# A change to a kernel

A Trainium2 kernel in raw Bass. Each change is traced through the code before it is run; then its result is given, and at the end why.

## The inputs

From the reference program:

~~~python
kernel_name = 'mk_decoder_preln_d1_seqx_r4_fce3a7'
~~~

The reference program's inputs, by name, type and shape:

~~~text
x: float32 [4, 512, 512]
ctx_1024: float32 [4, 512, 256]
L0_attn_g_norm: float32 [512]
L0_attn_Wq: float32 [512, 2048]
L0_attn_Wkv: float32 [512, 256]
L0_attn_Wout: float32 [2048, 512]
L0_attn_g_out: float32 [512]
L0_xattn_in_proj_w: float32 [512, 256]
L0_xattn_conv_w: float32 [512, 4]
L0_xattn_conv_b: float32 [512]
L0_xattn_x_proj_w: float32 [48, 512]
L0_xattn_dt_proj_w: float32 [512, 16]
L0_xattn_dt_proj_b: float32 [512]
L0_xattn_A_log: float32 [512, 16]
L0_xattn_D: float32 [512]
L0_ffn_gate_weight: float32 [32, 512]
L0_ffn_gate_up_proj: float32 [32, 384, 512]
L0_ffn_down_proj: float32 [32, 512, 192]
L0_ffn_layer_alpha: float32 []
~~~

## The kernel

This version passes the check below. Parts that the changes do not touch are left out, as marked.

~~~python
from contextlib import ExitStack
import numpy as np
import concourse.bass as bass
from concourse import mybir
F32 = mybir.dt.float32
F32R = mybir.dt.float32r
I32 = mybir.dt.int32
U32 = mybir.dt.uint32
ALU = mybir.AluOpType
ACT = mybir.ActivationFunctionType
AX = mybir.AxisListType.X
P = 128
NB, T, D = 4, 512, 512
TT, KT = T // P, D // P
H, DH = 16, 128
G = H // 4
GROUP = 4 * DH
DM, DI, DS, DC, DR = 256, 512, 16, 4, 16
ET, MT = DI // P, DM // P
XD = DR + 2 * DS
NE, INTER, TOPK, TAU = 32, 192, 8, 0.05
NTOK = NB * T
# ... lines 23 to 28 left out
SENT = TT * TOPK * 16
# ... lines 30 to 48 left out
C_BLK = C_TOK + NB * TT
# ... lines 50 to 54 left out
MAX_BLK = (NTOK * TOPK // P + MIN_BLK * NE + QUAD - 1) // QUAD * QUAD
# ... lines 56 to 75 left out
def constants():
# ... lines 77 to 83 left out
    c[:, C_TOK:C_BLK] = p[:, None] + P * np.arange(NB * TT)[None, :]
# ... lines 85 to 91 left out
def decoder_layer(nc, a):
    ctx = ExitStack()
    with ctx:
# ... lines 95 to 108 left out
        bc_dram = dram("bc_dram", [NB, 2 * DS, T])
        wq_dram = dram("wq_dram", [G, P, 2, KT, GROUP])
# ... lines 111 to 126 left out
        xn_hi, xn_lo = sb("xn_hi", [P, KT, T], F32R), sb("xn_lo", [P, KT, T], F32R)
        k_t = sb("k_t", [P, T])
        k_hi, k_lo = sb("k_hi", [P, T], F32R), sb("k_lo", [P, T], F32R)
        q_s = sb("q_s", [P, TT, 4, DH])
        q_two = sb("q_two", [P, 2, T])
        q_t = q_two[:, 0, :]
        q_hi, q_lo = sb("q_hi", [P, 3, T], F32R), sb("q_lo", [P, 3, T], F32R)
        probs = sb("probs", [P, KT, T])
        delta = sb("delta", [P, ET, T])
        du = sb("du", [P, ET, T])
        decay = sb("decay", [P, ET * (T + DC - 1)])
        x_pad = decay[:, :].rearrange("p (e t) -> p e t", e=ET)
        dA = decay[:, 0:ET * T]
        dA3 = dA.rearrange("p (e t) -> p e t", e=ET)
        dbu = sb("dbu", [P, ET, T])
        b_bc = sb("b_bc", [P, 2, T])
        c_bc = sb("c_bc", [P, 2, T])
        v_aug = sb("v_aug", [P, TT, DH + 1])
        o_s = sb("o_s", [P, TT, DH])
        k_n = o_s
        x_dbl = sb("x_dbl", [XD, T])
        junk = sb("junk", [P, 8, DH], mybir.dt.bfloat16)
        wout = sb("wout", [P, 4, D])
# ... lines 150 to 155 stand in the diff
        g_norm = sb("g_norm", [P, KT])
        g_out = sb("g_out", [P, D])
        conv_w = sb("conv_w", [P, ET, DC])
        conv_b = sb("conv_b", [P, ET])
        dt_b = sb("dt_b", [P, ET])
        d_skip = sb("d_skip", [P, ET])
        neg_a = sb("neg_a", [P, DS, ET])
        alpha = sb("alpha", [P, 1])
        norm = probs
        x_first = q_s[:].rearrange("p t j d -> p t (j d)")
        ctx_t, w_in = q_two[:], xf[:, 0:MT, :]
        wq_raw = o_t[:].rearrange("p h t -> p (h t)").rearrange("p (k n) -> p k n", k=KT)
        wkv_raw = b_bc[:].rearrange("p i t -> p (i t)").rearrange("p (k n) -> p k n", k=KT)
        raw_of = lambda g: wq_raw[:, :, g * GROUP:(g + 1) * GROUP]
        wq_hi = [wq[:, 0], wout[:].bitcast(F32R), x_sb[:].bitcast(F32R), y[:].bitcast(F32R)]
        wq_lo = [wq[:, 1]] + [raw_of(g).bitcast(F32R) for g in range(1, G)]
        y_end, o_c, end_s = o_t[:, 4:8, :], o_t[:, 8:12, :], o_t[:, 12:16, :]
# ... lines 173 to 186 left out
        r = {n: o_t[:].rearrange("p h t -> p (h t)")[:, 12 * T + i * TT * NE:12 * T + (i + 1) * TT * NE].rearrange("p (t e) -> p t e", t=TT)
# ... lines 188 to 207 left out
        rem_i, rem_f = sb("rem_i", [P, 1], I32), sb("rem_f", [P, 1])
        step_f, past_f, at_f = sb("step_f", [P, NE]), sb("past_f", [P, 2, NE]), sb("at_f", [P, 2])
        cols_f = sb("cols_f", [P, 6])
        tab = sb("tab", [P, T_LAST + 1], I32)
        blocks = sb("blocks", [1, 6 * P], I32)
        S = {n: sem(n) for n in """
            conv_in const_in small_in w_in_sb raw_in0 raw_in1 raw_in2 raw_in3 x_in xfirst_in ctx_in bc_written bc_in0 bc_in1 wkv_in wq_out0 wq_out1 wq_out2 wq_out3 wq_in0 wq_in1 wout_in0 wout_in1 wout_in2 wout_in3 x2_out
            inp_ps xT_ps kv_ps kT_ps qp_ps qT_ps s_ps pv_ps oT_ps xd_ps dt_ps wout_used op_ps yT_ps fT_ps lg_ps rank_ps
            neg_a_ok act_step rs_ln rs_seed xpad_ok tap_ok skip_ok xnT_ok ksq_ok v_ok kT_ok wqhi_ok wkvhi_ok u_ok xd_ok dt_ev sp_e sp_ln qss_ok qT_ok
            exp_ok dA_ok oT_ok oc_ok sz_ok fT_ok rexp_ok
            dve_step bn_ok ag_ok nw lnb_ok ln_x pad_ok wqlo_ok wkvlo_ok xlo_ok klo_ok qlo_ok conv_ok kn_ok q_ok scan_ok bc_free o_ok on_ok x1_ok zr_ok ys_ok x2_ok xf_ok dbu_ok den_ok du_ok y_ok chain
            lgs_ok act_ok slot_ok
            lists_in xf_out sent sent0 sent1 sent2 sent3 sent4 sent5 sent6 sent7
            w_in0 w_in1 get_in0 get_in1 get_in2 get_in3 add_in0 add_in1 add_in2 add_in3 blk_in0 blk_in1 blk_in2 blk_in3
# ... lines 222 to 228 stand in the diff
        def wait_apart(eng, semaphore, value):
            if isinstance(value, int):
                eng.wait_ge(semaphore, value)
                return
            count = eng.to_reg(value)
            eng.wait_ge(S["w_in_sb"], 16 * N_W)
            eng.wait_ge(semaphore, count)
        def wq_stored(eng):
            for g in range(G):
                eng.wait_ge(S[f"wq_out{g}"], 2 * 16)
        def more_blocks(eng, e):
            return eng.value_load(tab[0:1, bass.ds(e + T_MORE, 1)], min_val=MIN_BLK - 1, max_val=EXP_BLK - 1)
        def each_row(eng, row):
            for b in range(NB):
                row(b, row_places(b, b == NB - 1), b == NB - 1)
# ... lines 244 to 250 left out
        def _(sp):
# ... lines 252 to 254 left out
            def load_first(r):
                sp.dma_start(x_first, a["x"][bass.ds(r * T, T), :].rearrange("(t p) d -> p t d", p=P)).then_inc(S["xfirst_in"], 16)
            def load(dst, src):
                sp.dma_start(dst, src).then_inc(S["w_in_sb"], 16)
# ... lines 259 to 262 left out
            for g in range(G):
# ... lines 264 to 267 left out
            def load_x(r):
                sp.dma_start(x_sb[:], a["x"][bass.ds(r * T, T), :].rearrange("(t p) d -> p t d", p=P)).then_inc(S["x_in"], 16)
# ... lines 270 to 278 left out
            def load_bc(r, n):
                i = n % 2
                wait_apart(sp, S["bc_free"], r * DS + n)
                for dst, row in ((b_bc, n), (c_bc, DS + n)):
                    src = bc_dram[bass.ds(r, 1), row:row + 1, :].rearrange("o n t -> (o n t)")
                    sp.dma_start(dst[:, i, :], src.partition_broadcast(P)).then_inc(S[f"bc_in{i}"], 16)
# ... lines 285 to 296 left out
            def start_heads(r, b):
                for n in range(2, 6):
                    load_bc(r, n)
                if b is not None:
                    wait_apart(sp, S["x2_ok"], b * TT + TT)
                    sp.dma_start(out[bass.ds(b * T, T), :].rearrange("(t p) d -> p t d", p=P), x_sb[:]).then_inc(S["x2_out"], 16)
# ... lines 303 to 313 left out
            def store_xf(b):
                wait_apart(sp, S["xf_ok"], b * TT + TT)
                sp.dma_start(xf_dram[bass.ds(b * T, T), :].rearrange("(t p) d -> p t d", p=P), xf[:]).then_inc(S["xf_out"], 16)
            def row(b, at, last):
# ... lines 318 to 328 left out
                for h in range(4, H):
                    if h in (8, 11):
                        load_bc(b, 14 if h == 8 else 15)
                    sp.wait_ge(S["wout_used"], b * (H - 1) + (h - 3))
                    load_wout(h)
                if last:
                    wait_apart(sp, S["x2_ok"], b * TT + TT)
                    sp.dma_start(out[bass.ds(b * T, T), :].rearrange("(t p) d -> p t d", p=P), x_sb[:]).then_inc(S["x2_out"], 16)
# ... lines 337 to 355 left out
            sp.wait_ge(S["sent"], (NB - 1) * SENT)
            def load_quad(q, early=False):
                for r in range(QUAD):
                    if early and r % MIN_BLK == 0:
                        sp.wait_ge(S[f"sent{(q * QUAD + r) // MIN_BLK}"], TT * 16)
                    row = list_row(q, r)
                    first = early and q == 0
                    if not first:
                        wait_apart(sp, S[f"blk_in{r}"], q * 16)
                    load_get(q, r, row)
                    if first:
                        load_add(r, row)
                    elif not early or q * QUAD + r - 6 >= QUAD:
# ... lines 369 to 373 left out
            for q in range(TOPK * MIN_BLK // QUAD):
                load_quad(q, True)
            with sp.Fori(TOPK * MIN_BLK // QUAD, last_quad + 2) as q:
# ... lines 377 to 384 left out
            sp.wait_ge(S["x2_out"], NB * 16)
            sp.wait_ge(S["xf_out"], NB * 16)
        @block.tensor
        def _(pe):
            def transpose(out, src):
                return pe.transpose(out, src, ident)
            def norm_transposes(r, first, ks):
                pe.wait_ge(S["ln_x"], r * TT + TT)
                if first:
                    pe.wait_ge(S["tap_ok"], r * ET + ET)
                else:
                    pe.wait_ge(S["qT_ok"], r * H)
                    pe.wait_ge(S["qlo_ok"], r * G * 3)
                for k in ks:
                    if k >= 2 and not first:
# ... lines 400 to 403 left out
            def scan_input(r, first, e):
                pe.wait_ge(S["ctx_in"], r * 32 + 32)
                if not first and e < 2:
# ... lines 407 to 412 left out
            def keys_values(r, first):
                pe.wait_ge(S["xlo_ok"], r * KT + KT)
                pe.wait_ge(S["wkvlo_ok"], 1)
                if first:
                    pe.wait_ge(S["xd_ok"], r + 1)
                else:
                    pe.wait_ge(S["oT_ok"], r * H)
                    pe.wait_ge(S["slot_ok"], r - 1)
                for t in range(TT):
                    tile = slice(t * P, (t + 1) * P)
                    dst = bank_t[t // 2][:, (t % 2) * 2 * DH:(t % 2 + 1) * 2 * DH]
                    for k in range(KT):
                        pe.matmul(dst, xn_hi[:, k, tile], wkv_hi[:, k, :], start=(k == 0), stop=False)
                        pe.matmul(dst, xn_hi[:, k, tile], wkv_lo[:, k, :], start=False, stop=False)
                        mm = pe.matmul(dst, xn_lo[:, k, tile], wkv_hi[:, k, :], start=False, stop=(k == KT - 1))
                    mm.then_inc(S["kv_ps"], 1)
            def scan_params(r, first):
                if not first:
# ... lines 431 to 433 left out
                for e in range(ET):
                    mm = pe.matmul(bank_t[1][0:XD, :], w_x[:, e, :], state[:, e, :], start=(e == 0), stop=(e == ET - 1))
                mm.then_inc(S["xd_ps"], 1)
            def deltas(r, first):
                pe.wait_ge(S["xd_ok"], r + 1)
                if first:
# ... lines 440 to 456 left out
            def first_queries(r, first, ts):
                pe.wait_ge(S["xlo_ok"], r * KT + KT)
                pe.wait_ge(S["wqlo_ok"], SPLIT_ORDER.index(0) + 1)
                for t in ts:
                    if first and t >= 2:
                        pe.wait_ge(S["q_ok"], r * H * 4 + (t - 1) * 4)
                    elif t >= 2:
                        pe.wait_ge(S["dt_ev"], r * ET + ET)
                    elif first:
                        pe.wait_ge(S["dt_ev"], r * ET + ET)
                    q_piece(r * G, t)
# ... lines 468 to 474 left out
            def q_transposes(r, group, j):
                pe.wait_ge(S["q_ok"], r * H * 4 + group * 16 + 16)
                pe.wait_ge(S["qT_ok"], r * H + group * 4 + j)
                pe.wait_ge(S["qlo_ok"], r * G * 3 + group * 3 + j // 2)
# ... lines 479 to 482 left out
            def scores(r, h, group, j):
                if j == 0:
                    pe.wait_ge(S["qT_ok"], r * H + h + 1)
                else:
                    pe.wait_ge(S["klo_ok"], r + 1)
                    pe.wait_ge(S["qlo_ok"], r * G * 3 + group * 3 + j)
# ... lines 489 to 511 left out
            def next_queries(r, group, t):
                pe.wait_ge(S["q_ok"], r * H * 4 + group * 16 + (t + 3) * 4)
                pe.wait_ge(S["qT_ok"], r * H + group * 4 + 4)
                pe.wait_ge(S["qlo_ok"], r * G * 3 + group * 3 + 3)
                q_piece(r * G + group + 1, t)
# ... lines 517 to 619 left out
            def out_proj(b, h, ts=T_ORDER):
                pe.wait_ge(S["oT_ok"], b * H + h + 1)
                pe.wait_ge(S[f"wout_in{h % 4}"], b * G * 16 + (h // 4 * 16 + 16))
# ... lines 623 to 626 left out
                if h < H - 1 and ts[-1] == T_ORDER[-1]:
                    mm.then_inc(S["wout_used"], 1)
# ... lines 629 to 652 left out
            def ranks(b):
                pe.wait_ge(S["act_ok"], b + 1)
                pe.matmul(bank_t[0][:, 0:TT * NE], tri, r["act"], start=True, stop=False)
                pe.matmul(bank_t[0][:, 0:TT * NE], ones, carry[:].unsqueeze(1).to_broadcast([P, TT, NE]), start=False, stop=False)
                for t in range(TT - 1):
                    mm = pe.matmul(bank_t[0][:, (t + 1) * NE:TT * NE], ones, r["act"][:, t:t + 1, :].to_broadcast([P, TT - 1 - t, NE]),
# ... lines 659 to 671 left out
            def row(b, at, last):
# ... lines 673 to 678 left out
                for h in range(H):
# ... lines 680 to 684 left out
                    elif h == 4:
                        norm_transposes(b + 1, False, range(2, KT))
                    elif h == 6:
                        keys_values(b + 1, False)
                    elif h == 7:
                        first_queries(b + 1, False, range(2))
                    elif h == 9:
                        scan_input(b + 1, False, 0)
                        scan_input(b + 1, False, 1)
                    elif h == 10:
                        scan_input(b + 1, False, 2)
                        scan_input(b + 1, False, 3)
                    elif h == 12:
                        scan_params(b + 1, False)
                        deltas(b + 1, False)
                    elif h == 13:
# ... lines 701 to 712 left out
            pe.wait_ge(S["carry_ok"], NB)
# ... lines 714 to 769 left out
            first = expert_of(0, 0)
            pe.reg_mov(e_now, first)
            pe.reg_mov(e_next, expert_of(0, 1))
            xt(0, 0)
            gate_up(0, first, 0)
# ... lines 775 to 781 left out
        def _(act):
# ... lines 783 to 792 left out
            act.preload_act_table_set(EXP_SET)
            def norm_transposed(r, ks=range(KT)):
                for k in ks:
                    act.wait_ge(S["xT_ps"], r * KT + k + 1)
                    act.activation(xn_hi[:, k, :], bank_xT(r, k)[:], ACT.Identity, scale=g_norm[:, k:k + 1]).then_inc(S["xnT_ok"], 1)
            def scan_input(r, es=range(ET)):
                act.wait_ge(S["scan_ok"], r * H)
                for e in es:
                    act.wait_ge(S["inp_ps"], r * ET + e + 1)
                    act.activation(x_pad[:, e, DC - 1:], bank_q[e % 2][:], ACT.Copy).then_inc(S["xpad_ok"], 1)
                    act.wait_ge(S["pad_ok"], r + 1)
                    act.activation(dbu[:, e, DC - 1:], bank_q[e % 2][:, 0:T - DC + 1], ACT.Copy, scale=conv_w[:, e, 0:1]).then_inc(S["tap_ok"], 1)
            def first_norm(r):
                act.wait_ge(S["lnb_ok"], r + 1)
# ... lines 807 to 813 stand in the diff
                for e in range(ET):
                    act.wait_ge(S["conv_ok"], r * ET * (DC - 1) + e // 2 * 2 * (DC - 1) + 2 * (DC - 2) + e % 2 + 1)
                    act.activation(state[:, e, :], dbu[:, e, :], ACT.Silu, bias=conv_b[:, e:e + 1]).then_inc(S["u_ok"], 1)
                act.preload_act_table_set(EXP_SET)
            def keys_values(r, at):
                act.wait_ge(S["nw"], at.job("k") * 2)
                for t in range(TT):
                    act.wait_ge(S["kv_ps"], r * TT + (t // 2 * 2 + 2))
                    act.activation(junk[:, t, :], bank_t[t // 2][:, (t % 2) * 2 * DH:(t % 2) * 2 * DH + DH], ACT.Square,
                                   accum_out=rs_in[:, t:t + 1]).then_inc(S["ksq_ok"], 1)
                act.wait_ge(S["ksq_ok"], r * TT + TT)
                rs_seed(at.job("k"), rs_in[:, 0:TT], 1 / SCALE, EPS_L2 / SCALE)
                for half in range(2):
                    act.activation(v_aug[:, 2 * half:2 * half + 2, 0:DH], bank_t[half][:, :].rearrange("p (t n) -> p t n", t=2)[:, :, DH:],
# ... lines 828 to 831 left out
            def scan_params(r):
                def both(e):
                    act.wait_ge(S["dt_ps"], r * ET + e + 1)
                    act.activation(dbu[:, e, :], bank_q[e % 2][:], ACT.Abs, bias=dt_b[:, e:e + 1]).then_inc(S["act_step"], 1)
                    act.activation(delta[:, e, :], bank_q[e % 2][:], ACT.Relu, bias=dt_b[:, e:e + 1]).then_inc(S["dt_ev"], 1)
                def powers(i):
                    act.wait_ge(S["act_step"], r * ET + 2 * i + 3)
                    act.activation(dA3[:, 2 * i:2 * i + 2, :], dbu[:, 2 * i:2 * i + 2, :], ACT.Exp, scale=-1.0).then_inc(S["sp_e"], 1)
                def logs(i):
                    act.wait_ge(S["sp_e"], r * 2 + i + 1)
                    act.activation(du[:, 2 * i:2 * i + 2, :], dA3[:, 2 * i:2 * i + 2, :], ACT.Ln, bias=1.0).then_inc(S["sp_ln"], 1)
# ... lines 843 to 875 left out
            def q_transposed(r, group, j):
                for i in (j, j + 1):
                    act.wait_ge(S["qT_ps"], r * H + group * 4 + i + 1)
# ... lines 879 to 887 left out
            def decays(r, n):
                act.wait_ge(S["scan_ok"], r * DS + n)
# ... lines 890 to 895 left out
            def next_squares(r, group, t, at):
                name = f"g{group + 1}{'ab'[t // 2]}"
                before = at.job({"g1a": "q1", "g1b": "g1a", "g2a": "g1b", "g2b": "g2a", "g3a": "g2b", "g3b": "g3a"}[name])
                q_squares(r, group * 4 + 4 + t, t, at.job(name), before)
            def next_scaled(r, group, t, at):
                q_scaled(r, group * 4 + 4, t, at.job(f"g{group + 1}{'ab'[t // 2]}"))
# ... lines 902 to 930 left out
            def empty_lists(i):
                n = (NE + 1) // 3
                act.dma_start(lists.rearrange("(e p j) c -> p e (j c)", p=P, j=PADS)[:, i * n:i * n + n],
                              a["const"][:, C_ALL:].unsqueeze(1).to_broadcast([P, n, PADS * LIST_COLS])).then_inc(S["lists_in"], 16)
# ... lines 935 to 1038 left out
            def last_group(row):
                if isinstance(row, int) and row == 0:
                    empty_lists(2)
                for h in range(12, H - 1):
                    exps_divide(row, h)
                    if h == 12:
                        act.wait_ge(S["carry_ok"], row)
# ... lines 1046 to 1060 left out
            for dst, src in ((g_norm[:], a["g_norm"]), (w_x[:], a["w_x_t"].rearrange("(e p) k -> p e k", p=P)), (neg_a[:], a["a_log"]),
                             (dt_b[:], a["dt_b"]), (d_skip[:], a["d_skip"]), (w_dt[:], a["w_dt_t"])):
                act.dma_start(dst, src).then_inc(S["small_in"], 16)
# ... lines 1064 to 1096 left out
            def row(b, at, last):
# ... lines 1098 to 1103 left out
                if last:
                    act.wait_ge(S["qp_ps"], NB * H)
                    load_expert(0)
                    load_expert(1)
                    for n in range(13, DS):
# ... lines 1109 to 1193 left out
        def _(dve):
            chain = S["chain"]
            def newton(job, dst, w=4):
                dve.wait_ge(S["rs_seed"], job * 3 + 3)
                dve.scalar_tensor_tensor(out=rs_t[:, 0:w], in0=rs_x[:, 0:w], scalar=-0.5, in1=rs_yy[:, 0:w], op0=ALU.mult, op1=ALU.mult).then_inc(S["nw"], 1)
                dve.wait_ge(S["nw"], job * 2 + 1)
                dve.scalar_tensor_tensor(out=dst[:, 0:w], in0=rs_t[:, 0:w], scalar=1.5, in1=rs_y[:, 0:w], op0=ALU.add, op1=ALU.mult).then_inc(S["nw"], 1)
# ... lines 1201 to 1211 left out
            def apply(t, dst, src):
                return dve.tensor_scalar(dst, src, mv[:, t, 0:1], rs_n[:, t:t + 1], ALU.subtract, ALU.mult)
            dve.memset(v_aug[:, :, DH:], 1.0).then_inc(S["bc_free"], 1)
# ... lines 1215 to 1227 left out
            def first_norms(r, at):
# ... lines 1229 to 1231 left out
                dve.scalar_tensor_tensor(out=ln_bias[:], in0=mv[:, :, 0], scalar=-1.0, in1=rs_n[:], op0=ALU.mult, op1=ALU.mult).then_inc(S["lnb_ok"], 1)
            def pads(r, link):
                link(dve.memset(x_pad[:, :, 0:DC - 1], 0.0))
                dve.memset(dbu[:, :, 0:DC - 1], 0.0).then_inc(S["pad_ok"], 1)
            def convolution(r):
                for pair in range(ET // 2):
                    for c in range(1, DC):
                        for e in (2 * pair, 2 * pair + 1):
# ... lines 1240 to 1244 left out
                            dve.scalar_tensor_tensor(out=dbu[:, e, :], in0=x_pad[:, e, c:c + T], scalar=conv_w[:, e, c:c + 1], in1=dbu[:, e, :],
                                                     op0=ALU.mult, op1=ALU.add).then_inc(S["conv_ok"], 1)
# ... lines 1247 to 1249 left out
            def norm_lo(r, ks=range(KT)):
                for k in ks:
                    dve.wait_ge(S["xnT_ok"], r * KT + k + 1)
                    dve.scalar_tensor_tensor(out=xn_lo[:, k, :], in0=bank_xT(r, k)[:], scalar=g_norm[:, k:k + 1], in1=xn_hi[:, k, :].bitcast(F32),
                                             op0=ALU.mult, op1=ALU.subtract).then_inc(S["xlo_ok"], 1)
# ... lines 1255 to 1257 left out
            def q_rest(r, group, heads=(2, 3)):
                for i in heads:
                    dve.wait_ge(S["qT_ok"], r * H + group * 4 + i + 1)
                    dve.tensor_tensor(q_lo[:, i - 1, :], bank_qT[i][:], q_hi[:, i - 1, :].bitcast(F32), ALU.subtract).then_inc(S["qlo_ok"], 1)
            def keys(r, at):
                newton(at.job("k"), rs_r)
                for half in range(2):
                    dve.wait_ge(S["v_ok"], r * 2 + half + 1)
                    dve.tensor_tensor(k_n[:, 2 * half:2 * half + 2, :], bank_t[half][:, :].rearrange("p (t n) -> p t n", t=2)[:, :, 0:DH],
                                      rs_r[:, 2 * half:2 * half + 2].unsqueeze(2).to_broadcast([P, 2, DH]), ALU.mult).then_inc(S["kn_ok"], 1)
            def q_norm(job):
                newton(job, rs_r, 8)
            def deltas(r, link, between=lambda: None):
                for i in range(2):
                    half = lambda t: t[:, 2 * i:2 * i + 2, :]
                    dve.wait_ge(S["sp_ln"], r * 2 + i + 1)
                    link(dve.tensor_scalar(half(dbu), half(dA3), 1.0, -1.0, ALU.add, ALU.add))
                    link(dve.tensor_tensor(half(dbu), half(dA3), half(dbu), ALU.subtract))
                    link(dve.tensor_tensor(half(dbu), half(dbu), half(du), ALU.add))
                    link(dve.tensor_tensor(half(delta), half(delta), half(dbu), ALU.add))
                    if i == 0:
                        between()
                    dve.tensor_tensor(half(du), half(delta), half(state), ALU.mult).then_inc(S["du_ok"], 1)
            def first_column(r):
                dve.wait_ge(S["du_ok"], r * 2 + 2)
                dve.memset(dA3[:, :, 0:1], 0.0).then_inc(S["dve_step"], 1)
# ... lines 1284 to 1334 stand in the diff
                dve.tensor_tensor(part_w(w_lo, e, part, N_SPLIT), part_w(w_raw, e, part, N_RAW), part_w(w_hi, e, part, N_SPLIT).bitcast(F32),
                                  ALU.subtract).then_inc(S["wlo_ok"], 1)
            at = first_places()
            link = linked(at)
            pads(0, link)
            first_norms(0, at)
            dve.wait_ge(S["conv_in"], 2 * 16)
            convolution(0)
            dve.wait_ge(S["small_in"], 16 * N_SMALL)
            norm_lo(0)
            split_wq(SPLIT_ORDER[0])
            dve.wait_ge(S["wkvhi_ok"], 1)
            dve.tensor_tensor(wkv_lo[:], wkv_raw, wkv_hi[:].bitcast(F32), ALU.subtract).then_inc(S["wkvlo_ok"], 1)
            def between():
# ... lines 1349 to 1359 left out
            wide = lambda t: t[:].unsqueeze(2).to_broadcast([P, TT, NE])
            exp_row = lambda c: const[:, c:c + NE].unsqueeze(1).to_broadcast([P, TT, NE])
            tt, ts = dve.tensor_tensor, dve.tensor_scalar
            def red(link, dst, src, op, wait=True):
                link(dve.tensor_reduce(r1[dst][:].unsqueeze(2), src, AX, op), wait=wait)
            def out_stats(b, at):
                norm_stats(at, "o", lambda t: o_c[:, t, :], ready=lambda t: dve.wait_ge(S["oc_ok"], b * TT + T_ORDER.index(t) + 1), order=T_ORDER)
            def out_norm(b, at):
                newton(at.job("o"), rs_n)
                for t in range(TT):
                    dve.scalar_tensor_tensor(out=o_c[:, t, :], in0=o_c[:, t, :], scalar=mv[:, t, 0:1], in1=g_out[:],
                                             op0=ALU.subtract, op1=ALU.mult).then_inc(S["on_ok"], 1)
                dve.wait_ge(S["x_in"], b * 16 + 16)
                for t in range(TT):
                    dve.wait_ge(S["on_ok"], b * TT + t + 1)
                    dve.scalar_tensor_tensor(out=x_sb[:, t, :], in0=o_c[:, t, :], scalar=rs_n[:, t:t + 1], in1=x_sb[:, t, :],
                                             op0=ALU.mult, op1=ALU.add).then_inc(S["x1_ok"], 1)
            def gate_stats(b, at):
                norm_stats(at, "z", lambda t: x_sb[:, t, :], ready=lambda t: dve.wait_ge(S["x1_ok"], b * TT + t + 1))
            def gate_norm(b, at):
# ... lines 1380 to 1386 stand in the diff
            def add_scan(b, t, last):
                dve.wait_ge(S["yT_ps"], b * TT + t + 1)
                dve.tensor_tensor(x_sb[:, t, :], x_sb[:, t, :], (bank_s[t % 2] if last else bank_t[0])[:], ALU.add).then_inc(S["x2_ok"], 1)
            def final_stats(b, at):
                norm_stats(at, "f", lambda t: x_sb[:, t, :], ready=lambda t: dve.wait_ge(S["x2_ok"], b * TT + t + 1))
            def final_norm(b, at):
                newton(at.job("f"), rs_n)
                wait_apart(dve, S["xf_out"], b * 16)
                for t in range(TT):
                    apply(t, xf[:, t, :], x_sb[:, t, :]).then_inc(S["xf_ok"], 1)
            def tokens(b, link):
                wait_apart(dve, S["sent"], b * SENT)
                link(dve.tensor_copy(entry[:, :, NE:].bitcast(I32), const[:, bass.ds(b * TT + C_TOK, TT)].unsqueeze(2)))
            def softmax_top(b, link, last):
# ... lines 1401 to 1404 left out
            def active(b, link):
                dve.wait_ge(S["rexp_ok"], b + 1)
                red(link, "sm", r["pr"][:], ALU.add)
                link(dve.reciprocal(r1["rc"][:], r1["sm"][:]))
                link(tt(r["pr"][:], r["pr"][:], wide(r1["rc"]), ALU.mult), True)
# ... lines 1410 to 1413 left out
                red(link, "s8", p8[:], ALU.add)
# ... lines 1415 to 1417 left out
                link(ts(r["ct"][:], r["sel"][:], 3.0e38, -3.0e38, ALU.mult, ALU.add), wait=False)
                link(tt(r["tvn"][:], r["pr"][:], r["sel"][:], ALU.mult))
                link(tt(r["tvn"][:], r["tvn"][:], wide(r1["r8"]), ALU.mult))
                link(ts(r["scl"][:], r["tvn"][:], alpha[:, 0:1], None, ALU.mult))
                link(dve.scalar_tensor_tensor(out=r["act"][:], in0=r["scl"][:], scalar=TAU, in1=r["sel"][:], op0=ALU.is_ge, op1=ALU.mult), wait=False)
                link(tt(r["fb"][:], r["scl"][:], r["ct"][:], ALU.add))
                red(link, "any", r["act"][:], ALU.max, wait=False)
                red(link, "mx2", r["fb"][:], ALU.max)
                link(ts(r1["any"][:], r1["any"][:], -1.0, 1.0, ALU.mult, ALU.add), wait=False)
                link(tt(r["cand"][:], r["fb"][:], wide(r1["mx2"]), ALU.is_equal))
                link(tt(r["ct"][:], r["tvn"][:], r["cand"][:], ALU.mult))
                link(dve.scalar_tensor_tensor(out=r["ct"][:], in0=r["cand"][:], scalar=-1.0, in1=r["ct"][:], op0=ALU.add, op1=ALU.add))
                red(link, "m2", r["ct"][:], ALU.max)
                link(tt(r["cand"][:], r["ct"][:], wide(r1["m2"]), ALU.is_equal))
                link(tt(r["fb"][:], r["cand"][:], exp_row(C_REV), ALU.mult))
                red(link, "m3", r["fb"][:], ALU.max)
                link(tt(r["fb"][:], r["fb"][:], wide(r1["m3"]), ALU.is_equal))
                link(tt(r["fb"][:], r["fb"][:], wide(r1["any"]), ALU.mult))
                tt(r["act"][:], r["act"][:], r["fb"][:], ALU.max).then_inc(S["act_ok"], 1)
                dve.wait_ge(S["act_ok"], b + 1)
            def weights(b, link):
                link(tt(r["wts"][:], r["tvn"][:], r["act"][:], ALU.mult))
                red(link, "s2", r["wts"][:], ALU.add)
                link(ts(r1["s2"][:], r1["s2"][:], 1e-12, None, ALU.max))
                link(dve.reciprocal(r1["rw"][:], r1["s2"][:]))
                link(tt(entry[:, :, 0:NE], r["wts"][:], wide(r1["rw"]), ALU.mult))
            def slots(b, link):
                dve.wait_ge(S["rank_ps"], b + 1)
                link(tt(r["slv"][:], exp_row(C_BASE), bank_t[0][:, 0:TT * NE].rearrange("p (t e) -> p t e", t=TT), ALU.subtract))
                link(tt(r["slv"][:], r["slv"][:], r["act"][:], ALU.mult), True)
                for t in range(TT):
                    link(dve.max(s8[:, t, :], r["slv"][:, t, :]), wait=(t == TT - 1))
                ts(slot[:], s8[:], -1.0, float(BIG), ALU.mult, ALU.add).then_inc(S["slot_ok"], 1)
                dve.wait_ge(S["slot_ok"], b + 1)
                link(dve.tensor_reduce(row_n[:].unsqueeze(2), r["act"][:].rearrange("p t e -> p e t"), AX, ALU.add))
                tt(carry[:], carry[:], row_n[:], ALU.add).then_inc(S["carry_ok"], 1)
                dve.wait_ge(S["carry_ok"], b + 1)
            def first_group(row, at, b, link):
                tail = b is not None
                if tail:
                    out_stats(b, at)
                state_input(row, 0)
                q_rest(row, 0, (1,))
                if tail:
                    out_norm(b, at)
                q_rest(row, 0)
                if tail:
                    gate_stats(b, at)
                denominators(row, 0)
                state_scan(row, 0)
                state_product(row, 0)
# ... lines 1469 to 1487 stand in the diff
            def second_group(row, at, b, link):
                tail = b is not None
                denominators(row, 4)
                state_scan(row, 3)
# ... lines 1492 to 1498 stand in the diff
                state_input(row, 4)
                q_norm(at.job("g2a"))
                state_scan(row, 4)
                if tail:
# ... lines 1503 to 1509 stand in the diff
                state_scan(row, 5)
                q_norm(at.job("g2b"))
                if tail:
                    add_scan(b, 3, False)
                    final_stats(b, at)
                state_product(row, 5)
                denominators(row, 7)
# ... lines 1517 to 1523 stand in the diff
                tail = b is not None
                denominators(row, 8)
                state_scan(row, 6)
# ... lines 1527 to 1533 stand in the diff
                denominators(row, 9)
# ... lines 1535 to 1541 stand in the diff
                state_product(row, 8)
                q_norm(at.job("g3b"))
# ... lines 1544 to 1550 stand in the diff
                    weights(b, link)
                q_rest(row, 3)
                state_scan(row, 9)
                denominators(row, 12)
                if tail:
                    slots(b, link)
            start_at = [at]
            def row(b, at, last):
                before = b - 1 if b > 0 else None
                tail_link = linked(start_at[0]) if b > 0 else None
                first_group(b, start_at[0], before, tail_link)
                second_group(b, start_at[0], before, tail_link)
                third_group(b, GroupPlaces(start_at[0], at), before, tail_link)
                assert start_at[0].steps == (ROW_STEPS if b > 0 else FIRST_STEPS), start_at[0].steps
                last_group(b)
                start_at[0] = at
                link = linked(at)
                if last:
                    for n in range(12, DS):
# ... lines 1570 to 1574 left out
                    gated(b)
                    for t in range(TT):
                        add_scan(b, t, True)
                    final_stats(b, at)
                    final_norm(b, at)
                    tokens(b, link)
                    dve.wait_ge(S["oT_ok"], NB * H)
                    for e in range(2):
                        for part in range(2):
                            split(e, part)
                    softmax_top(b, link, True)
                    active(b, link)
                    weights(b, link)
                    slots(b, link)
                    return
# ... lines 1590 to 1596 stand in the diff
                whole_state(b, 13)
# ... lines 1598 to 1604 stand in the diff
                pads(b + 1, link)
                convolution(b + 1)
                deltas(b + 1, link)
                q_norm(at.job("q1"))
                k_rest(b + 1)
                first_column(b + 1)
            each_row(dve, row)
            gu_bank, ht_bank = bank_s[0], bank_s[1]
            steps = [0]
            def step(ins):
                steps[0] += 1
                ins.then_inc(S["cnt_step"], 1)
                dve.wait_ge(S["cnt_step"], steps[0])
            dve.memset(x_blk[:], 0.0).then_inc(S["blank_ok"], 1)
            counts = ht_bank[:, 0:NE]
            last_nb, last_cum = nb_f[:, NE - 1:NE], cum_f[:, NE - 1:NE]
            each_blk = lambda v: v[:].unsqueeze(1).to_broadcast([P, 2, NE])
            blk_no = const[:, C_BLK:C_ROW].unsqueeze(2).to_broadcast([P, 2, NE])
            dve.wait_ge(S["cnt_ps"], 1)
            step(dve.tensor_scalar(nb_i[:], counts, float((MIN_BLK - 1) * P + 1), float(P - 1), ALU.max, ALU.add))
            step(dve.tensor_scalar(nb_i[:], nb_i[:], P.bit_length() - 1, None, ALU.arith_shift_right))
            step(dve.tensor_copy(nb_f[:], nb_i[:]))
            step(dve.tensor_tensor_scan(cum_f[:], ones[:, 0:NE], nb_f[:], 0.0, ALU.mult, ALU.add))
            step(dve.tensor_scalar(rem_i[:], last_cum, -1.0, None, ALU.mult))
            step(dve.tensor_scalar(rem_i[:], rem_i[:], QUAD - 1, None, ALU.bitwise_and))
            step(dve.tensor_copy(rem_f[:], rem_i[:]))
            step(dve.tensor_tensor(last_nb, last_nb, rem_f[:], ALU.add))
            step(dve.tensor_tensor(last_cum, last_cum, rem_f[:], ALU.add))
            step(dve.tensor_tensor(before_f[:], cum_f[:], nb_f[:], ALU.subtract))
            step(dve.tensor_scalar(step_f[:], nb_f[:], -float(P), float(CAP), ALU.mult, ALU.add))
            step(dve.tensor_tensor(past_f[:], each_blk(cum_f), blk_no, ALU.is_le))
            step(dve.tensor_reduce(at_f[:].unsqueeze(2), past_f[:], AX, ALU.add))
            step(dve.tensor_scalar(cols_f[:, 4:6], at_f[:], float(NE - 1), None, ALU.min))
            step(dve.tensor_tensor(past_f[:], past_f[:], each_blk(step_f), ALU.mult))
            step(dve.tensor_reduce(at_f[:].unsqueeze(2), past_f[:], AX, ALU.add))
            step(dve.tensor_tensor(cols_f[:, 0:2], at_f[:], const[:, C_ROW:C_ADD], ALU.add))
            step(dve.tensor_tensor(past_f[:], each_blk(before_f), blk_no, ALU.is_equal))
            step(dve.tensor_reduce(at_f[:].unsqueeze(2), past_f[:], AX, ALU.add))
            dve.scalar_tensor_tensor(out=cols_f[:, 2:4], in0=at_f[:], scalar=16.0, in1=const[:, C_ADD:C_ALL], op0=ALU.mult, op1=ALU.add).then_inc(S["cols_ok"], 1)
            step(dve.tensor_scalar(tab[:, T_MORE:T_MORE + NE], nb_f[:], -1.0, None, ALU.add))
            dve.tensor_scalar(tab[:, T_LAST:], last_cum, 1.0 / QUAD, -1.0, ALU.mult, ALU.add).then_inc(S["tab_ok"], 1)
# ... lines 1646 to 1649 left out
            def xt(blk):
                wait_apart(dve, S["xthi_ok"], blk + 1)
                flat = lambda x: x[:, bass.ds(blk % 2, 1)].rearrange("p o k t -> p (o k t)")
                dve.tensor_tensor(flat(xt_lo), pair[:, bass.ds(blk % 2, 1), :].rearrange("p o n -> p (o n)"), flat(xt_hi).bitcast(F32),
                                  ALU.subtract).then_inc(S["xtlo_ok"], 1)
            def hidden(blk):
                half = P // 2
                dve.wait_ge(S["silu_ok"], blk + 1)
                dve.tensor_tensor(h_sb[:, 0:P], silu_g[:, 0:P], gu_bank[:, INTER:INTER + P], ALU.mult).then_inc(S["h_ok"], 1)
                twice = lambda t: t.unsqueeze(1).to_broadcast([P, 2, half])
                dve.tensor_tensor(h_sb[:, P:].rearrange("p (o c) -> p o c", o=2), twice(silu_g[:, P:]), twice(gu_bank[:, INTER + P:2 * INTER]),
                                  ALU.mult).then_inc(S["h_ok"], 1)
# ... lines 1662 to 1690 left out
            with dve.Fori(0, NE - 2) as e:
                expert(e, True)
            expert(NE - 2, False)
            expert(NE - 1, False, True)
        @block.gpsimd
        def _(pool):
            def load_wq(r, group):
                wait_apart(pool, S["qp_ps"], r * H + group * 4)
                for half in range(2):
                    ks = slice(half * KT // 2, (half + 1) * KT // 2)
                    pool.dma_start(wq[:, :, ks], wq_dram[group][:, :, ks]).then_inc(S[f"wq_in{half}"], 16)
            def send(t, k, sent):
                pool.indirect_dma_start(out=lists, out_offset=bass.IndirectOffsetOnAxis(ap=slot[:, t, k:k + 1].bitcast(U32), axis=0),
                                        in_=entry[:, t, :], in_offset=None, bounds_check=LIST_ROWS - 1, oob_is_err=False).then_inc(sent, 16)
            for parity in range(2):
# ... lines 1706 to 1725 stand in the diff
                        send(t, k, S[f"sent{k}"])
            def get(r):
                pool.indirect_dma_start(out=x_blk[:, r, :], out_offset=None, in_=xf_dram,
                                        in_offset=bass.IndirectOffsetOnAxis(ap=get_ids[:, r:r + 1].bitcast(U32), axis=0),
                                        bounds_check=NTOK - 1, oob_is_err=False).then_inc(S[f"blk_in{r}"], 16)
            def add(r):
                pool.indirect_dma_start(out=out, out_offset=bass.IndirectOffsetOnAxis(ap=add_ids[:, r:r + 1].bitcast(U32), axis=0),
                                        in_=y_ring[:, r, :], in_offset=None, compute_op=ALU.add).then_inc(S[f"added{r % 2}"], 16)
            def get_next(q, r):
                far = r + QUAD + 2
                fq, fr = far // QUAD, far % QUAD
                wait_apart(pool, S[f"get_in{fr}"], q * 32 + (fq * 32 + 32))
                wait_apart(pool, S["xt_ps"], q * QUAD + (far - QUAD + 1))
                get(fr)
            def landed_before(q, r):
                return pool.value_load(blocks[0:1, bass.ds(q * QUAD + (B_LANDED + r), 1)], min_val=ADDED0 - 16, max_val=ADDED0 + MAX_BLK * 8)
            def add_pair(q, r):
# ... lines 1743 to 1745 left out
                for i in range(2):
# ... lines 1747 to 1749 left out
                    add(r + i)
            pool.wait_ge(S["slot_ok"], NB)
            send_last(range(0, 5))
            pool.wait_ge(S["xf_out"], NB * 16)
# ... lines 1754 to 1759 left out
            pool.wait_ge(S["x2_out"], NB * 16)
            for r in range(2):
                get_next(-1, r + 2)
            for q in range(2):
                for r in range(0, QUAD, 2):
                    k = q * 2 + r // 2 + 5
                    if k < TOPK:
# ... lines 1767 to 1786 left out
def kernel(**inputs):
# ... lines 1788 to 1790 left out
    tiles = lambda v: v.reshape(-1, P).T
    arrays = {
        "x": i["x"].reshape(NTOK, D),
        "ctx_t": i["ctx_1024"].transpose(0, 2, 1).reshape(NB * DM, T),
        "g_norm": tiles(i["attn_g_norm"]),
        "wq": i["attn_Wq"], "wkv": i["attn_Wkv"], "wout": i["attn_Wout"], "g_out": i["attn_g_out"],
        "w_in_t": i["xattn_in_proj_w"].T,
        "conv_w": i["xattn_conv_w"], "conv_b": tiles(i["xattn_conv_b"]),
        "w_x_t": i["xattn_x_proj_w"].T, "w_dt_t": i["xattn_dt_proj_w"].T, "dt_b": tiles(i["xattn_dt_proj_b"]),
        "a_log": i["xattn_A_log"].reshape(ET, P, DS).transpose(1, 2, 0), "d_skip": tiles(i["xattn_D"]),
        "w_gate_t": i["ffn_gate_weight"].T,
# ... lines 1802 to 1811 left out
    return res.results[0]["out_0"][:NTOK].reshape(NB, T, D)
~~~

## The check

Each version is built for the chip and then run in the instruction-level simulator with its race detector on. The run must end, and the outputs must be finite and agree with the reference within bounds. A version can fail by a data race, a semaphore race, a deadlock, NaN or inf, wrong values, a read of memory that it has not written, or a refusal by the build. The simulator fills memory that was never written with NaN and refuses most reads of bytes that still belong to an earlier tile.

## Change 1, to the kernel above

~~~diff
--- before.py
+++ after.py
@@ -150,6 +150,7 @@
         o_t = sb("o_t", [P, H, T])
         y = sb("y", [P, ET, T])
         state = sb("state", [P, ET, T])
+        place = lambda n: state if n % 2 else dbu
         w_x = sb("w_x", [P, ET, XD])
         w_dt = sb("w_dt", [DR, DI])
         w_gate = sb("w_gate", [P, KT, NE])
@@ -222,7 +223,7 @@
             cnt_ps xt_ps gu_ps ht_ps y_ps
             whi_ok xthi_ok silu_ok hthi_ok yb_ok
             cnt_step blank_ok tab_ok cols_ok rows_ps rows_ok wlo_ok xtlo_ok h_ok htlo_ok
-            carry_ok added0 added1
+            carry_ok added0 added1 sum_in
             """.split()}
         N_W, N_SMALL = 3, 6
         block = ctx.enter_context(nc.Block())
@@ -807,7 +808,7 @@
                 for t in range(TT):
                     act.activation(norm[:, t, :], x_first[:, t, :], ACT.Identity, scale=rs_n[:, t:t + 1], bias=ln_bias[:, t:t + 1]).then_inc(S["ln_x"], 1)
             def skip(r):
-                act.wait_ge(S["y_ok"], r * DS)
+                act.wait_ge(S["y_ok"], r * 2)
                 for e in range(ET):
                     act.activation(y[:, e, :], state[:, e, :], ACT.Copy, scale=d_skip[:, e:e + 1]).then_inc(S["skip_ok"], 1)
             def scan_u(r):
@@ -1284,51 +1285,57 @@
                 dve.wait_ge(S["dve_step"], r + 2)
             def state_input(r, n):
                 i = n % 2
+                if n >= 2:
+                    dve.wait_ge(S["sum_in"], (r * (DS - 2) + n - 1) * 16)
+                elif n == 1:
+                    dve.wait_ge(S["skip_ok"], r * ET + ET)
                 dve.wait_ge(S[f"bc_in{i}"], r * (DS // 2) * 32 + (n // 2 * 32 + 32))
-                dve.tensor_tensor(dbu[:], du[:], b_bc[:, i:i + 1, :].to_broadcast([P, ET, T]), ALU.mult).then_inc(S["dbu_ok"], 1)
+                dve.tensor_tensor(place(n)[:], du[:], b_bc[:, i:i + 1, :].to_broadcast([P, ET, T]), ALU.mult).then_inc(S["dbu_ok"], 1)
             def state_scan(r, n):
                 dve.wait_ge(S["dA_ok"], r * DS * ET + n * ET + ET)
                 dve.wait_ge(S["dbu_ok"], r * DS + n + 1)
-                if n == 0:
-                    dve.wait_ge(S["skip_ok"], r * ET + ET)
-                dve.tensor_tensor_scan(state[:].rearrange("p e t -> p (e t)"), dA, dbu[:].rearrange("p e t -> p (e t)"), 0.0,
-                                       ALU.mult, ALU.add).then_inc(S["scan_ok"], 1)
+                flat = place(n)[:].rearrange("p e t -> p (e t)")
+                dve.tensor_tensor_scan(flat, dA, flat, 0.0, ALU.mult, ALU.add).then_inc(S["scan_ok"], 1)
             def state_product(r, n):
                 i = n % 2
                 dve.wait_ge(S["scan_ok"], r * DS + n + 1)
-                dve.tensor_tensor(dbu[:], state[:], c_bc[:, i:i + 1, :].to_broadcast([P, ET, T]), ALU.mult).then_inc(S["bc_free"], 1)
-            def state_sum(r, n, dst=y):
-                dve.wait_ge(S["bc_free"], r * DS + n + 2)
-                dve.tensor_tensor(dst[:], y[:], dbu[:], ALU.add).then_inc(S["y_ok"], 1)
-                dve.wait_ge(S["y_ok"], r * DS + n + 1)
+                dve.tensor_tensor(place(n)[:], place(n)[:], c_bc[:, i:i + 1, :].to_broadcast([P, ET, T]), ALU.mult).then_inc(S["bc_free"], 1)
+            def late_sum(r):
+                dve.wait_ge(S["sum_in"], (r + 1) * (DS - 2) * 16)
+                dve.wait_ge(S["bc_free"], r * DS + DS)
+                dve.tensor_tensor(y[:], y[:], place(DS - 2)[:], ALU.add).then_inc(S["y_ok"], 1)
+            def last_sum(r):
+                dve.wait_ge(S["wout_used"], r * (H - 1) + 8)
+                dve.wait_ge(S["y_ok"], r * 2 + 1)
+                dve.wait_ge(S["bc_free"], r * DS + DS + 1)
+                dve.tensor_tensor(y_end, y[:], place(DS - 1)[:], ALU.add).then_inc(S["y_ok"], 1)
+                dve.wait_ge(S["y_ok"], r * 2 + 2)
             def denominators(r, h):
                 o = pair_o[:, :, 0:2 * (DH + 1)].rearrange("p h (t n) -> p h t n", t=2)
                 dve.wait_ge(S["pv_ps"], r * H * 2 + h * 2 + 2)
                 dve.reciprocal(den[:].rearrange("p (h t o) -> p h t o", h=2, o=1), o[:, :, :, DH:]).then_inc(S["den_ok"], 1)
             def whole_state(r, n, between=None):
                 state_scan(r, n)
+                if n == DS - 1:
+                    late_sum(r)
                 state_product(r, n)
                 if between is not None:
                     between()
                 if n == DS - 1:
-                    dve.wait_ge(S["wout_used"], r * (H - 1) + 8)
-                state_sum(r, n, y_end if n == DS - 1 else y)
-                if n < DS - 1:
+                    last_sum(r)
+                else:
                     state_input(r, n + 1)
             def last_group(r):
                 state_product(r, 9)
-                state_sum(r, 9)
                 denominators(r, 13)
                 state_input(r, 10)
                 state_scan(r, 10)
                 state_product(r, 10)
                 denominators(r, 14)
-                state_sum(r, 10)
                 state_input(r, 11)
                 state_scan(r, 11)
                 denominators(r, 15)
                 state_product(r, 11)
-                state_sum(r, 11)
                 state_input(r, 12)
             def split(e, part):
                 dve.wait_ge(S["whi_ok"], e * 2 + (part + 1))
@@ -1380,7 +1387,7 @@
                 newton(at.job("z"), rs_n)
                 dve.scalar_tensor_tensor(out=z_bias[:], in0=mv[:, :, 0], scalar=-1.0, in1=rs_n[:], op0=ALU.mult, op1=ALU.mult).then_inc(S["zr_ok"], 1)
             def gated(b):
-                dve.wait_ge(S["y_ok"], b * DS + DS)
+                dve.wait_ge(S["y_ok"], b * 2 + 2)
                 for t in range(TT):
                     dve.wait_ge(S["sz_ok"], b * TT + t + 1)
                     dve.tensor_tensor(end_s[:, t, :], y_end[:, t, :], end_s[:, t, :], ALU.mult).then_inc(S["ys_ok"], 1)
@@ -1469,19 +1476,16 @@
                 if tail:
                     gate_norm(b, at)
                 denominators(row, 1)
-                state_sum(row, 0)
                 q_norm(at.job("g1a"))
                 state_input(row, 1)
                 state_scan(row, 1)
                 denominators(row, 2)
                 state_product(row, 1)
-                state_sum(row, 1)
                 state_input(row, 2)
                 state_scan(row, 2)
                 q_norm(at.job("g1b"))
                 state_product(row, 2)
                 denominators(row, 3)
-                state_sum(row, 2)
                 q_rest(row, 1, (1,))
                 state_input(row, 3)
                 q_rest(row, 1)
@@ -1492,7 +1496,6 @@
                 if tail:
                     gated(b)
                 state_product(row, 3)
-                state_sum(row, 3)
                 if tail:
                     add_scan(b, 0, False)
                 denominators(row, 5)
@@ -1503,7 +1506,6 @@
                     add_scan(b, 1, False)
                 state_product(row, 4)
                 denominators(row, 6)
-                state_sum(row, 4)
                 if tail:
                     add_scan(b, 2, False)
                 state_input(row, 5)
@@ -1517,7 +1519,6 @@
                 if tail:
                     final_norm(b, at)
                 q_rest(row, 2, (1,))
-                state_sum(row, 5)
                 q_rest(row, 2)
                 state_input(row, 6)
             def third_group(row, at, b, link):
@@ -1527,7 +1528,6 @@
                 if tail:
                     tokens(b, link)
                 state_product(row, 6)
-                state_sum(row, 6)
                 state_input(row, 7)
                 state_scan(row, 7)
                 state_product(row, 7)
@@ -1535,7 +1535,6 @@
                 q_norm(at.job("g3a"))
                 if tail:
                     softmax_top(b, link, False)
-                state_sum(row, 7)
                 state_input(row, 8)
                 denominators(row, 10)
                 state_scan(row, 8)
@@ -1544,7 +1543,6 @@
                 if tail:
                     active(b, link)
                 denominators(row, 11)
-                state_sum(row, 8)
                 q_rest(row, 3, (1,))
                 state_input(row, 9)
                 if tail:
@@ -1590,7 +1588,6 @@
                 first_norms(b + 1, at)
                 state_scan(b, 12)
                 state_product(b, 12)
-                state_sum(b, 12)
                 norm_lo(b + 1, range(2))
                 state_input(b, 13)
                 norm_lo(b + 1, range(2, KT))
@@ -1598,7 +1595,6 @@
                 state_scan(b, 14)
                 keys(b + 1, at)
                 state_product(b, 14)
-                state_sum(b, 14)
                 state_input(b, 15)
                 q_norm(at.job("q0"))
                 whole_state(b, 15)
@@ -1706,20 +1702,38 @@
                 for row, rows in ((0, 32), (32, 16), (48, 16)):
                     row += parity * P // 2
                     pool.dma_start(out[NTOK + row:NTOK + row + rows, :], a["x"][row:row + rows, :]).then_inc(S[f"added{parity}"], 16)
+            def add_up(r, n):
+                if n == 0:
+                    wait_apart(pool, S["skip_ok"], r * ET + ET)
+                else:
+                    pool.wait_ge(S["sum_in"], (r * (DS - 2) + n) * 16)
+                pool.wait_ge(S["bc_free"], r * DS + n + 2)
+                pool.dma_start(y[:], place(n)[:], accum_op=ALU.add).then_inc(S["sum_in"], 16)
+            sends = [(t, k) for t in range(TT) for k in range(TOPK)]
+            SENDS = {9: 4, 10: 5, 11: 6, 12: 7, 13: 10}
             wq_stored(pool)
-            for group in range(1, G):
-                load_wq(0, group)
-            load_wq(1, 0)
-            for b in range(NB - 1):
-                for group in range(1, G):
-                    load_wq(b + 1, group)
-                if b + 2 < NB:
-                    load_wq(b + 2, 0)
-                wait_apart(pool, S["slot_ok"], b + 1)
-                pool.wait_ge(S["lists_in"], 3 * 16)
-                for t in range(TT):
-                    for k in range(TOPK):
-                        send(t, k, S["sent"])
+            for b in range(NB):
+                load_wq(b, 1)
+                add_up(b, 0)
+                add_up(b, 1)
+                load_wq(b, 2)
+                for n in range(2, 5):
+                    add_up(b, n)
+                load_wq(b, 3)
+                for n in range(5, 8):
+                    add_up(b, n)
+                if b + 1 < NB:
+                    load_wq(b + 1, 0)
+                add_up(b, 8)
+                for n in range(9, DS - 2):
+                    add_up(b, n)
+                    if n == 9 and b > 0:
+                        pool.wait_ge(S["slot_ok"], b)
+                        pool.wait_ge(S["lists_in"], 16)
+                    if b > 0:
+                        first = sum(SENDS[m] for m in range(9, n))
+                        for t, k in sends[first:first + SENDS[n]]:
+                            send(t, k, S["sent"])
             def send_last(ks):
                 for k in ks:
                     for t in range(TT):
~~~

### Trace

1. Hunks in order.
 - `place(n)`: `state` for odd n, `dbu` for even n.
 - New semaphore `sum_in`.
 - `skip` waits `y_ok` at r*2.
 - `state_input`, `state_scan` and `state_product` work in `place(n)`. `state_sum` is gone. `late_sum` and `last_sum` are new. `whole_state` and `last_group` are adapted.
 - `gated` waits `y_ok` at b*2+2.
 - All `state_sum` calls are removed.
 - Pool: `add_up` is an accumulating DMA into `y`. `load_wq` and the sends are interleaved per row. The wait on `lists_in` goes from 3*16 to 16.

2. Buffer reuse. Does `state_input(r, n)` overwrite data still being summed? `add_up(r, n)` raises `sum_in` to (r*14+n+1)*16. `state_input(n)` reuses the buffer of n-2, whose sum ends at (r*14+n-1)*16, the exact wait. For r=0: n=2 waits 16, n=8 waits 112, n=15 waits 224. For r=3, n=2 waits 43*16. Each `add_up(r, n)` with n above 0 waits for the previous total, and `add_up(r,0)` waits `skip_ok`, which follows the row before through `y_ok`, so only one is in flight. The counts are exact.

3. First uses. n=0 writes `dbu`. Its last users are `deltas`, whose operations are linked, and `first_column` waits `du_ok` r*2+2. n=1 writes `state`, which `skip` reads on ScalarE. The wait `skip_ok` r*4+4 covers that read, and the `du` product is covered by `du_ok`. TensorE reads `state` in `scan_params`, and the dt values used for `du` derive from that result. No overlap is left.

4. `bc_free`. The memset gives 1 and product n gives r*16+n+2. `add_up` waits exactly r*16+n+2, so it reads a finished product. `late_sum` waits r*16+16, which is product 14, and `last_sum` waits r*16+17, which is product 15. The DVE page warns that a same-engine read after write needs a wait. `scan` waits `dbu_ok`, `product` waits `scan_ok`, and the sums wait `bc_free`, so each link has one.

5. `y`. `skip(r)` writes `y` after `y_ok` 2r, which is `last_sum(r-1)`. `add_up(r,0)` waits `skip_ok` r*4+4. The Trainium skill's DMA page warns that an accumulating DMA loses updates beside any other access to the same bytes. Adds 0 to 13 are chained through the full count of `sum_in`, and `late_sum` waits (r+1)*14*16. `last_sum` waits `y_ok` 2r+1, then 2r+2. `gated` waits 2b+2. `y` is safe. Accumulation is issued from GpSimd, as that page demands, SBUF to SBUF in fp32.

6. Row turnover. `pads(b+1)` memsets `dbu`, and the Silu rewrites `state`. `late_sum` read `dbu` and `last_sum` read `state`. The closing wait `y_ok` r*2+2 precedes `pads` in DVE order, and Silu waits `conv_ok`, which comes later. Closed.

7. In-place operations. The scan has out equal to data1, and the product has out equal to in0. Both have two tensor inputs, so no 2-port mode splits the stream, and each element is read before its own place is written. All operands start at partition 0.

8. Can Pool deadlock against DVE? `load_wq(b,1)` needs `qp_ps` b*16+4. Those pieces need q0 work already done on DVE in the previous phase, not sum 0. `load_wq(b,2)` needs b*16+8. The last of those pieces waits `q_ok` at 24, needing job g1a, which DVE does before `state_input(1)`; DVE next needs Pool's add 2 at `state_input(4)`, after g1b. `load_wq(b,3)` sits before add 5, needed at `state_input(7)`, after g2a and g2b. `load_wq(b+1,0)` sits before add 8, needed at `state_input(10)`, after g3a and g3b. In the other direction, group 2 weights need product 1, and group 3 weights need product 4. The placement of `next_queries` in the heads is left out, but no cycle shows. The load order (0,1),(0,2),(0,3),(1,0)... is that of before.

9. Sends. `SENDS` sums to 4+5+6+7+10 = 32 = TT*TOPK. At b=1, n=9, Pool waits `slot_ok` 1. DVE does `slots(0)` at the end of `third_group(1)`, before `state_product(1, 9)`. That product already released `add_up(1, 9)`, so the wait is met at once. `tokens(b)` waits `sent` at b*SENT. Those sends were issued in Pool row b, and `tokens(b)` runs in DVE row b+1 (or at the end of row 3). `entry` and `slot` are rewritten only after that wait. Closed.

10. `lists_in`. Old line: `pool.wait_ge(S["lists_in"], 3 * 16)`. New line: `pool.wait_ge(S["lists_in"], 16)`. Who increments? `empty_lists(i)` does `act.dma_start(lists...[:, i*n:i*n+n], ...).then_inc(S["lists_in"], 16)` with n = 33//3 = 11. The three shares are experts 0-10, 11-21 and 22 onward. `empty_lists(2)` is issued in `last_group` when row is 0; the calls for 0 and 1 are in left-out lines. The total is 48, which agrees with the old constant.

11. What does 16 prove? All three DMAs raise one semaphore, each through up to 16 independent engines. The DMA page says that an issuing engine's DMAs do not complete in FIFO order, and that early completions of a later DMA can fill the count of an earlier one. So the threshold 16 can be met by any of the three, or by a mixture. It does not prove even share 0 complete.

12. Does another edge order shares 1 and 2 before the sends? `slot_ok` 1 comes from DVE, downstream of ScalarE work of row 1. That proves only that ScalarE issued `empty_lists(2)`, never that it landed. `sent` waits concern later rows. No printed line other than this waits on `lists_in`; a hidden ScalarE wait on it cannot be excluded, though 3*16 on Pool would then have been redundant. A send of row 0 scatters `entry` into `lists` at slots of all experts, including 11-31, while the fill of those rows is unordered with it. In time the fill probably landed long before, so values would likely be right, but the race detector does not go by luck.

13. Which form is met first? The wait is executed before the first `send`, so its ambiguity comes first: three increments from DMAs can meet one threshold below their sum. The code splits such streams elsewhere (`bc_in0/1`, `wout_in0..3`, `raw_in0..3`) or waits for the full total. The overlap of the scatter with the fill in `lists` is the second consequence, a data race in DRAM.

14. Weighing. The scan, product and sum rearrangement closes in all its counts. The one open place is `lists_in` at 16, present on every schedule. The forecast is a semaphore race at that wait in Pool's row 1, with a data race on `lists` as the close alternative.

Verdict before the run: it fails with a semaphore race (chance of passing: 10 in 100).

### Result

The version failed with a semaphore race.

~~~text
SemaphoreRace: Pool (I-13716) waits for semaphore $202 lists_in >= 16, which can be met by Activation (I-7460) (incremented it to 16) and also by Activation (I-7802) (incremented it to 48): on hardware the wait may pass after either.
~~~

## Trying a fix

Steps 10 to 13 found this fault. Pool's `lists_in >= 16` is I-13716; the ScalarE fills I-7460 (to 16) and I-7802 (to 48) are two of the three `empty_lists` DMAs. The repair must count all three, so the wait needs the full total, 3 * 16.

~~~diff
--- before.py
+++ after.py
@@ -1730,5 +1730,5 @@
                     if n == 9 and b > 0:
                         pool.wait_ge(S["slot_ok"], b)
-                        pool.wait_ge(S["lists_in"], 16)
+                        pool.wait_ge(S["lists_in"], 3 * 16)
                     if b > 0:
                         first = sum(SENDS[m] for m in range(9, n))
~~~

At 48 every one of the three increments is counted, so no single fill or mixture can meet the wait, and all rows of `lists` are filled before the first send. The last fill is issued in row 0, so the row 1 wait adds no cycle. The risk left is a second fault that this one hid, in the `sum_in` chain, in the sums of `y` or in the order of Pool's loads; the counts recounted in steps 2 to 8 hold. Chance of passing: 85 in 100.

The patched version passed the check.

The pass confirms that the full total closes the race and that no second fault showed behind it. The patch cures the fault and adds no more order than the sends into `lists` need. It gives up only the lowered threshold, a line of the change; the accumulating DMAs and the spread sends stay. That the fills are issued early enough rests partly on left-out calls. The patched version was not run on a chip.

## Why change 1 failed

The deciding rule comes from the Trainium skill's DMA page: completion is not FIFO per issuing engine, and DMAs in flight on one semaphore can fill each other's count, so a threshold of one DMA's share identifies no fill. Before the change the wait for `3 * 16` protected the sends, since only all three fills together reach it.

On a chip the ordering is truly missing: nothing printed, apart from this wait, makes Pool wait for the fills to land. `slot_ok` shows at most that ScalarE had issued them. The harm depends on a late fill and is unlikely in time; not run.

The trace in hindsight. The forecast before the first run was right, and steps 10 to 13 decided it. Step 10 took the issue of fills 0 and 1 from the total, since their calls are left out; the message's 16 and 48 fit that. Step 8 found no cycle although the placement of `next_queries` is left out, and step 12 could not exclude a hidden ScalarE wait. The pass of the patched version, which differs from the failing one only in this constant, settles the scan, product, sum and Pool interleaving for the simulator only. The second fault named in the trace, the scatter unordered with the fills of `lists`, is absent there because its wait needs 48.

To carry over. When a change moves a wait on a semaphore that several DMAs raise, or lowers its threshold, list the increments whose data the following instructions need and check that the threshold counts them all. Every increment that it does not count must be ordered after the wait or after the increments that it counts; if one is ordered after neither, the threshold does not say which DMA has landed. The `sum_in` waits are sound below their final total because each add waits for the one before; the three fills of `lists` have no such order.
